# A change to a kernel

A Trainium2 kernel in raw Bass. Each change is traced through the code before it is run; then its result is given, and at the end why.

## The inputs

From the reference program:

~~~python
kernel_name = 'mk_decoder_postln_d2_seqx_r4_151b4e'
~~~

The reference program's inputs, by name, type and shape:

~~~text
x: float32 [16, 128, 512]
ctx_2048: float32 [16, 128, 512]
L0_attn_wq_down: float32 [512, 192]
L0_attn_q_norm_w: float32 [192]
L0_attn_wq_up: float32 [192, 2048]
L0_attn_wq_rope: float32 [192, 1024]
L0_attn_wkv_down: float32 [512, 128]
L0_attn_kv_norm_w: float32 [128]
L0_attn_wkv_up: float32 [128, 4096]
L0_attn_wk_rope: float32 [512, 64]
L0_attn_wo: float32 [2048, 512]
L0_xattn_W_q: float32 [128, 512]
L0_xattn_W_kv: float32 [128, 1024]
L0_xattn_W_out: float32 [512, 128]
L0_xattn_b_out: float32 [128]
L0_ffn_in_gamma: float32 [512]
L0_ffn_in_beta: float32 [512]
L0_ffn_agg_w: float32 [512, 512]
L0_ffn_agg_b: float32 [512]
L0_ffn_pn_gamma: float32 [512]
L0_ffn_pn_beta: float32 [512]
L0_ffn_d1_w: float32 [512, 2048]
L0_ffn_d1_b: float32 [2048]
L0_ffn_d2_w: float32 [2048, 512]
L0_ffn_d2_b: float32 [512]
L0_ffn_bc_w: float32 [512, 512]
L0_ffn_bc_b: float32 [512]
L0_ffn_gate_w: float32 [512, 512]
L0_ffn_gate_b: float32 [512]
L0_ffn_out_gamma: float32 [512]
L0_ffn_out_beta: float32 [512]
L1_attn_Wq: float32 [512, 512]
L1_attn_bq: float32 [512]
L1_attn_Wk: float32 [512, 512]
L1_attn_bk: float32 [512]
L1_attn_Wv: float32 [512, 512]
L1_attn_bv: float32 [512]
L1_attn_Wo: float32 [512, 512]
L1_attn_bo: float32 [512]
L1_xattn_w: float32 [512]
L1_xattn_u: float32 [512]
L1_ffn_w1: float32 [2048, 512]
L1_ffn_w2: float32 [512, 2048]
~~~

## The kernel

This version passes the check below. Parts that the changes do not touch are left out, as marked.

~~~python
from contextlib import ExitStack
import concourse.bass as bass
from concourse import mybir
F32 = mybir.dt.float32
F32R = mybir.dt.float32r
BF16 = mybir.dt.bfloat16
ACT = mybir.ActivationFunctionType
ALU = mybir.AluOpType
X = mybir.AxisListType.X
B, T, D = 16, 128, 512
NC = D // 128
H0, QR, KVR, DN, DR = 16, 192, 128, 128, 64
# ... lines 13 to 17 left out
    def __init__(self, ctx, nc, name, uses, shared=None):
# ... lines 19 to 22 left out
        self.before = {}
# ... lines 24 to 27 left out
        self.after = {u: self.before[u] + parts for u, parts in uses}
# ... lines 29 to 35 left out
class Steps:
    def __init__(self, ctx, nc, name, steps):
        self.sem = ctx.enter_context(nc.semaphore(name))
        self.steps = steps.split()
        self.n = len(self.steps)
        self.given = 0
    def did(self, step):
        assert self.steps[self.given % self.n] == step, (step, self.steps[self.given % self.n])
        self.given += 1
        return self.sem, 1
    def at(self, b, step):
        return b * self.n + self.steps.index(step) + 1
# ... lines 48 to 50 left out
def wait_apart(eng, sem, value, tick):
    eng.wait_ge(sem, value)
    eng.sem_inc(tick, 1)
def reciprocal_deviation(pool, moments, at, steps, b, var, rstd, power, eps, tick, one="eps", two="rstd"):
    wait_apart(pool, moments, at, tick)
# ... lines 56 to 58 left out
def layer0_attention(nc, dram):
    with ExitStack() as ctx:
        def sb(name, shape, dt=F32):
            return ctx.enter_context(nc.sbuf_tensor(name, shape, dt))
        def sem(name):
            return ctx.enter_context(nc.semaphore(name))
# ... lines 65 to 182 left out
        at = Bank(ctx, nc, "at", [("x", 1), ("c", 4), ("p0", 1), ("p1", 1), ("p2", 1), ("p3", 1), ("k0", 1), ("k1", 1)])
# ... lines 184 to 195 left out
        rms_ready = Steps(ctx, nc, "rms_steps", "eps rstd")
# ... lines 197 to 202 left out
        n1_rstd = Steps(ctx, nc, "norm1_rstd_steps", "eps rstd")
# ... lines 204 to 215 left out
        n2_rstd = Steps(ctx, nc, "norm2_rstd_steps", "eps rstd")
# ... lines 217 to 231 left out
        def earlier(b, t, k):
            if t >= k:
                return b, t - k
            return None if isinstance(b, int) and b == 0 else (b - 1, t - k + TX)
# ... lines 236 to 261 left out
        def _(pe):
            def first(b):
                return isinstance(b, int) and b == 0
# ... lines 265 to 439 left out
        def _(act):
# ... lines 441 to 497 left out
            def output(b, h):
                if h == 4:
                    act.wait_ge(ay.filled, ay.full(b, "ya"))
                elif h == 0 and not (isinstance(b, int) and b == 0):
# ... lines 502 to 557 left out
        def _(dve):
            for bank in banks:
                dve.engine_nop().then_inc(bank.drained, START)
            def attn(b, s):
# ... lines 562 to 596 left out
                if s - 2 in SC:
                    g = SC.index(s - 2)
                    dve.wait_ge(a_exp, b * 4 + g + 1)
                    dve.reciprocal(ainv[:, g, :], asum[:, g, :]).then_inc(a_inv, 1)
# ... lines 601 to 620 left out
            def inverse(b, t):
                bank = xs[t % 2]
                dve.wait_ge(bank.drained, bank.read(b, f"s{t}"))
                dve.reciprocal(xinv[:, t % 4:t % 4 + 1], xsum[:, t % 4:t % 4 + 1]).then_inc(x_inv, 1)
# ... lines 625 to 753 left out
def thought(nc, dram, W, ident, identb, tick, tick2):
    with ExitStack() as ctx:
        def sb(name, shape, dt=F32):
            return ctx.enter_context(nc.sbuf_tensor(name, shape, dt))
# ... lines 758 to 782 left out
        with ExitStack() as c:
            act_s = Steps(c, nc, "first_scalar", "tT")
            dve_s = Steps(c, nc, "first_vector", "stats moments normed scaled t th")
            pool_s = Steps(c, nc, "first_gpsimd", "power ones eps rstd")
            pe_s = Steps(c, nc, "first_tensor", "t agg")
# ... lines 788 to 802 left out
            def _(pool):
                pool.memset(power[:], -0.5).then_inc(*pool_s.did("power"))
                pool.memset(ones[:], 1.0).then_inc(*pool_s.did("ones"))
                pool.wait_ge(dve_s.sem, dve_s.at(0, "moments"))
# ... lines 807 to 810 left out
            def _(dve):
                dve.wait_ge(weights_in, 80)
                dve.bn_stats(st[:, 0:6], th[:]).then_inc(*dve_s.did("stats"))
                dve.wait_ge(dve_s.sem, dve_s.at(0, "stats"))
                dve.bn_aggr(st[:, 6:8], st[:, 0:6]).then_inc(*dve_s.did("moments"))
# ... lines 816 to 839 left out
        with ExitStack() as c:
            act_s = Steps(c, nc, "steps_scalar", "g0 g1 w1b g2 w2b g3")
            dve_s = Steps(c, nc, "steps_vector", "stats moments normed scaled t biased "
                          "sum1 mean1 inv1 a10 a11 a12 a13 shift1 diag1 sum2 mean2 inv2 a2 shift2 diag2")
            pool_s = Steps(c, nc, "steps_gpsimd", "eps rstd")
# ... lines 845 to 865 left out
            def _(pool):
                with pool.Fori(0, K_STEPS) as k:
                    reciprocal_deviation(pool, dve_s.sem, dve_s.at(k, "moments"), pool_s, k, st[:, 7:8], rs[:],
                                         power[:], 1e-6, tick)
            @block.vector
            def _(dve):
# ... lines 872 to 881 left out
                with dve.Fori(0, K_STEPS) as k:
                    dve.wait_ge(dy.drained, k * 1 + START)
                    dve.bn_stats(st[:, 0:6], th[:]).then_inc(*dve_s.did("stats"))
                    wait_apart(dve, dve_s.sem, dve_s.at(k, "stats"), tick2)
                    dve.bn_aggr(st[:, 6:8], st[:, 0:6]).then_inc(*dve_s.did("moments"))
# ... lines 887 to 900 left out
                    dve.reciprocal(winv[:], wscale[:]).then_inc(*dve_s.did("inv1"))
                    dve.wait_ge(dve_s.sem, dve_s.at(k, "inv1"))
# ... lines 903 to 919 left out
                    dve.reciprocal(winv[:, 0:1], wscale[:, 0:1]).then_inc(*dve_s.did("inv2"))
                    dve.wait_ge(dve_s.sem, dve_s.at(k, "inv2"))
# ... lines 922 to 1025 left out
        with ExitStack() as c:
            steps = Steps(c, nc, "last_steps", "turned tT bc summed halved")
# ... lines 1028 to 1049 left out
            @block.vector
            def _(dve):
                dve.wait_ge(steps.sem, steps.at(0, "turned"))
                dve.tensor_copy(tT[:].rearrange("p c m -> p (c m)"), tp[:, 0:NC * B]).then_inc(*order["tT"])
                dve.wait_ge(steps.sem, steps.at(0, "bc"))
                dve.tensor_tensor(t[:], ps[0:B, :], small["bcb"][:], ALU.add).then_inc(*order["summed"])
                dve.wait_ge(steps.sem, steps.at(0, "summed"))
                dve.tensor_scalar(t[:], t[:], 0.5, None, ALU.mult).then_inc(*order["halved"])
H1, D1 = 16, 32
def second_layer(nc, dram, W, ident, identb, tick, tick2):
    with ExitStack() as ctx:
        def sb(name, shape, dt=F32):
            return ctx.enter_context(nc.sbuf_tensor(name, shape, dt))
        def sem(name):
            return ctx.enter_context(nc.semaphore(name))
        gate = sb("gate", [128, NC, D])
        wq, wk, wv, wo = (sb(n, [128, NC, D]) for n in ("wq1", "wk1", "wv1", "wo1"))
        rows = {n: sb(n, [128, D]) for n in ("gb", "og", "ob", "bo")}
        cols = {n: sb(n, [128, 4]) for n in ("bq", "bk", "bv", "wu", "ww")}
        causal = sb("causal2", [128, 128])
        power = sb("power2", [128, 1])
        wreset = sb("wreset", [128, NC, T])
        reset = sb("reset", [128, NC, T])
        x2 = sb("x2t", [128, D])
        hb = sb("hbt", [128, D])
        xT = sb("xTt", [128, NC, 128])
        tg = sb("tg", [128, D])
        r3 = sb("r3", [128, D])
        st = sb("st3", [128, 8])
        rs = sb("rs3", [128, 1])
        st4 = sb("st4", [128, 8])
        rs4 = sb("rs4", [128, 1])
        x3b = sb("x3b", [128, D])
        r4 = sb("r4", [128, D])
        x3T = sb("x3Tt", [128, NC, 128])
        qT = sb("qT1", [128, 4, 128])
        kT = sb("kT1", [128, 4, 128])
        v = sb("v1", [128, D])
        p = sb("p1", [128, 4, D])
        pT = sb("pT1", [128, 4, D])
        pmax = sb("pmax", [128, 4, 4])
        psum = sb("psum", [128, 4, 4])
        pinv = sb("pinv", [128, 4, 4])
        oT = sb("oT1", [128, 4, 128])
        x4 = sb("x4", [128, D])
        x4r = sb("x4r", [128, D])
        cx = sb("cx", [128, D])
        kk = sb("kk", [128, D])
        vv = sb("vv", [128, D])
        uk = sb("uk", [128, D])
        on = sb("on", [128, D + 1])
        pn = sb("pn", [128, D + 1])
        qn = sb("qn", [128, D + 1])
        ob_ = sb("obefore", [128, D])
        no = sb("no", [128, D])
        ae = sb("ae", [128, 2, D])
        a2 = sb("a2e2", [128, 2, D])
        r5 = sb("r5", [128, D])
        x5 = sb("x5", [128, D])
        st5 = sb("st5", [128, 8])
        rs5 = sb("rs5", [128, 1])
        sc = sb("sc", [128, 8])
        tq = sb("tq", [128, D])
        hmax = sb("hmax", [128, 4])
        xq = sb("xq", [128, D], BF16)
        xqT = sb("xqT", [128, NC, 128], BF16)
        h = sb("h1", [128, HID])
        hq = sb("hq", [128, HID], BF16)
        hqT = sb("hqT", [128, NH, 128], BF16)
        e = Bank(ctx, nc, "e", [("x2T", 1), ("gate", 1)])
        f = [Bank(ctx, nc, "f0", [("x3T", 1), ("s0", 1), ("p0", 1), ("o", 1), ("y", 1)]),
             Bank(ctx, nc, "f1", [("q", 1), ("s1", 1), ("p1", 1)]),
             Bank(ctx, nc, "f2", [("k", 1), ("s2", 1), ("p2", 1)]),
             Bank(ctx, nc, "f3", [("v", 1), ("s3", 1), ("p3", 1)])]
        kv = Bank(ctx, nc, "kv", [("kT", 1), ("vT", 1)])
        g = [Bank(ctx, nc, "g0", [("wkv", 1), ("h0", 1), ("h2", 1), ("t0", 1), ("t2", 1), ("y", 1)]),
             Bank(ctx, nc, "g1", [("xq", 1), ("h1", 1), ("h3", 1), ("t1", 1), ("t3", 1)])]
        weights_in = sem("second_weights_loaded")
        set_up = sem("recurrence_tables_made")
        x2_in, hb_in, cx_in, stored = sem("x2_loaded"), sem("half_broadcast_loaded"), sem("ctx2_loaded"), sem("out_stored")
# ... lines 1130 to 1136 stand in the diff
        A3 = Steps(ctx, nc, "stage3_scalar", "x4r expo expn")
        P3 = Steps(ctx, nc, "stage3_gpsimd", "uk before wo ev")
        D4 = Steps(ctx, nc, "stage4_vector", "stats moments x5 amax clip inv127 s127 m127 round bound "
                   "hm0 hm1 hm2 hm3 hmax hclip hinv hs127 hm127 hround0 hbound0 hround1 hbound1 scaled stats6 moments6 out")
        A4 = Steps(ctx, nc, "stage4_scalar", "xq g0 g1 g2 g3 hq0 hq1")
        P4 = Steps(ctx, nc, "stage4_gpsimd", "eps rstd eps6 rstd6")
        SLOTS = 9
        def pipeline(eng, stages):
            def iteration(i):
                for s in range(SLOTS):
                    for lead, stage in stages:
                        if not isinstance(i, int) or 0 <= i + lead < B:
                            stage(i + lead, s)
            for i in range(-4, 0):
                iteration(i)
            with eng.Fori(0, B - 4) as i:
                iteration(i)
            for i in range(B - 4, B):
                iteration(i)
        def first(b):
            return isinstance(b, int) and b == 0
        block = ctx.enter_context(nc.Block())
        def row(name, b):
            return dram[name][bass.ds(b, 1)].rearrange("o p n -> (o p) n") if not isinstance(b, int) else dram[name][b]
        @block.sync
        def _(sp):
            names = [(gate, "gate"), (wq, "wq1"), (wk, "wk1"), (wv, "wv1"), (wo, "wo1")]
            sp.dma_start(x2[:], dram["x2"][0]).then_inc(x2_in, 16)
            sp.dma_start(hb[:], dram["hb"][0:1, :].to_broadcast([128, D])).then_inc(hb_in, 16)
            sp.dma_start(cx[:], dram["ctx"][0]).then_inc(cx_in, 16)
            for tile, name in names:
                sp.dma_start(tile[:], dram[name]).then_inc(weights_in, 16)
            for n, tile in rows.items():
                sp.dma_start(tile[:], dram[n].to_broadcast([128, D])).then_inc(weights_in, 16)
# ... lines 1171 to 1177 stand in the diff
                    sp.wait_ge(hb_in, b * 16 + 16)
                    sp.dma_start(hb[:], dram["hb"][bass.ds(b + 1, 1), :].to_broadcast([128, D])).then_inc(hb_in, 16)
            def next_ctx(b, s):
                if s == 1 and not (isinstance(b, int) and b == B - 1):
                    sp.wait_ge(kv.filled, kv.full(b, "vT"))
                    sp.wait_ge(cx_in, b * 16 + 16)
                    sp.dma_start(cx[:], row("ctx", b + 1)).then_inc(cx_in, 16)
            def store(b, s):
                if s == 8:
                    sp.wait_ge(D4.sem, D4.at(b, "out"))
                    sp.dma_start(row("out", b), r5[:]).then_inc(stored, 16)
            pipeline(sp, ((0, store), (1, next_ctx), (3, next_x2)))
            sp.wait_ge(stored, B * 16 + START)
        @block.tensor
        def _(pe):
            def turn(bank, use, b, src, to=None):
                pe.wait_ge(bank.drained, bank.empty(b, use))
                half = src.dtype == BF16
                dst = bank.t[:].bitcast(BF16) if half else bank.t[:]
                for c in range(4):
                    mm = pe.transpose(dst[:, c * 128:(c + 1) * 128], src[:, c * 128:(c + 1) * 128],
                                      identb[:] if half else ident[:])
                mm.then_inc(bank.filled, 1)
            def stage1(b, s):
# ... lines 1202 to 1208 stand in the diff
                    mm.then_inc(e.filled, 1)
            def stage2a(b, s):
                if s == 4:
                    pe.wait_ge(D1_.sem, D1_.at(b, "x3"))
                    turn(f[0], "x3T", b, r3[:])
                if s == 5:
                    pe.wait_ge(f[0].drained, f[0].read(b, "x3T"))
                    for bank, use, w in ((f[1], "q", wq), (f[2], "k", wk)):
                        pe.wait_ge(bank.drained, bank.empty(b, use))
                        for m in range(4):
                            for c in range(NC):
# ... lines 1220 to 1230 stand in the diff
                        pe.wait_ge(f[j].drained, f[j].empty(b, f"s{j}"))
                        r = slice(j * D1, (j + 1) * D1)
                        for m in range(4):
# ... lines 1234 to 1244 stand in the diff
                        for m in range(4):
                            n = (4 * m + j) * D1
# ... lines 1247 to 1253 stand in the diff
                    mm.then_inc(f[0].filled, 1)
            def stage3(b, s):
                if s == 0:
                    pe.wait_ge(D2.sem, D2.at(b, "x4"))
                    turn(kv, "kT", b, x4[:])
                if s == 1:
                    pe.wait_ge(cx_in, b * 16 + 16)
                    turn(kv, "vT", b, cx[:])
            def stage4(b, s):
                if s == 0:
                    pe.wait_ge(D3.sem, D3.at(b, "y"))
                    turn(g[0], "wkv", b, no[:])
                if s == 2:
                    pe.wait_ge(A4.sem, A4.at(b, "xq"))
                    turn(g[1], "xq", b, xq[:])
                if s in (3, 4):
                    if s == 3:
                        pe.wait_ge(g[1].drained, g[1].read(b, "xq"))
                    for n in (2 * s - 6, 2 * s - 5):
                        bank = g[n % 2]
                        pe.wait_ge(bank.drained, bank.empty(b, f"h{n}"))
                        for c in range(NC):
                            mm = pe.matmul(bank.t[:], xqT[:, c, :], W["w1q"][:, c, n * D:(n + 1) * D],
                                           start=(c == 0), stop=(c == NC - 1))
                        mm.then_inc(bank.filled, 1)
                if s == 6:
                    for n in range(4):
                        pe.wait_ge(A4.sem, A4.at(b, f"hq{n // 2}"))
                        turn(g[n % 2], f"t{n}", b, hq[:, n * D:(n + 1) * D])
                if s == 7:
                    pe.wait_ge(g[1].drained, g[1].read(b, "t3"))
                    pe.wait_ge(g[0].drained, g[0].empty(b, "y"))
                    for c in range(NH):
                        mm = pe.matmul(g[0].t[:], hqT[:, c, :], W["w2q"][:, c, :], start=(c == 0), stop=(c == NH - 1))
                    mm.then_inc(g[0].filled, 1)
            pe.wait_ge(weights_in, 14 * 16)
            pipeline(pe, ((1, stage3), (2, stage2b), (3, stage2a), (4, stage1), (0, stage4)))
        @block.scalar
        def _(act):
            def drain(bank, use, b, out, **kw):
                act.wait_ge(bank.filled, bank.full(b, use))
                src = bank.t[:].bitcast(BF16)[:, 0:D] if out.dtype == BF16 else bank.t[:]
                act.activation(out, src, ACT.Copy, **kw).then_inc(bank.drained, 1)
            def flat(t):
                return t.rearrange("p c m -> p (c m)")
# ... lines 1299 to 1311 stand in the diff
                        act.wait_ge(D2.sem, D2.at(b, f"max{j}"))
                        for m in range(4):
                            tile = p[:, j, m * 128:(m + 1) * 128]
# ... lines 1315 to 1322 stand in the diff
                    drain(kv, "kT", b, kk[:])
                if s == 1:
                    if not first(b):
                        act.wait_ge(g[0].drained, g[0].read(b - 1, "wkv"))
                    act.activation(x4r[:], x4[:], ACT.Copy).then_inc(*A3.did("x4r"))
                if s == 2:
                    act.wait_ge(D3.sem, D3.at(b, "e"))
                    act.activation(ae[:], ae[:], ACT.Exp).then_inc(*A3.did("expo"))
                    act.wait_ge(D3.sem, D3.at(b, "e2"))
                    act.activation(a2[:], a2[:], ACT.Exp).then_inc(*A3.did("expn"))
            def stage4(b, s):
                if s == 2:
                    act.wait_ge(D4.sem, D4.at(b, "bound"))
                    act.activation(xq[:], tq[:], ACT.Copy, bias=-MAGIC).then_inc(*A4.did("xq"))
                    drain(g[1], "xq", b, flat(xqT[:]))
                if s == 4:
                    for n in range(4):
                        act.wait_ge(g[n % 2].drained, g[n % 2].read(b, f"h{n}"))
                        act.activation(h[:, n * D:(n + 1) * D], h[:, n * D:(n + 1) * D], ACT.Gelu_apprx_tanh)\
                            .then_inc(*A4.did(f"g{n}"))
                if s == 6:
                    for n in range(2):
                        act.wait_ge(D4.sem, D4.at(b, f"hbound{n}"))
                        act.activation(hq[:, n * HID // 2:(n + 1) * HID // 2], h[:, n * HID // 2:(n + 1) * HID // 2], ACT.Copy,
# ... lines 1347 to 1353 stand in the diff
            pool.memset(power[:], -0.5).then_inc(*cst.did("power"))
            pool.memset(causal[:], 0.0).then_inc(*cst.did("causal"))
            pool.memset(reset[:], 0.0).then_inc(*cst.did("reset"))
            pool.memset(on[:, 0:1], 0.0).then_inc(*cst.did("w"))
            pool.memset(pn[:, 0:1], 0.0)
            pool.memset(qn[:, 0:1], 0.0).then_inc(*cst.did("z"))
            pool.wait_ge(cst.sem, cst.at(0, "z"))
            pool.affine_select(out=causal[:], in_=causal[:], compare_op=ALU.is_ge, fill=MASKED, base=0,
                               pattern=[[-1, 128]], channel_multiplier=1).then_inc(*cst.did("mask"))
            pool.memset(reset[:, :, 0:1], NEVER).then_inc(*cst.did("r"))
            pool.wait_ge(weights_in, 14 * 16)
            pool.wait_ge(cst.sem, cst.at(0, "r"))
            pool.tensor_tensor(wreset[:], reset[:], cols["ww"][:].rearrange("p (c o) -> p c o", o=1)
                               .to_broadcast([128, NC, T]), ALU.add).then_inc(*cst.did("resets"))
# ... lines 1368 to 1383 stand in the diff
                if s == 4:
                    pool.wait_ge(D1_.sem, D1_.at(b, "x3"))
# ... lines 1386 to 1400 stand in the diff
                if s == 0:
                    pool.wait_ge(kv.drained, kv.read(b, "kT"))
                    pool.tensor_tensor(uk[:].rearrange("p (c t) -> p c t", c=NC), kk[:].rearrange("p (c t) -> p c t", c=NC),
                                       cols["wu"][:].rearrange("p (c o) -> p c o", o=1).to_broadcast([128, NC, T]),
                                       ALU.add).then_inc(*P3.did("uk"))
                if s == 1:
                    pool.wait_ge(D3.sem, D3.at(b, "on"))
                    pool.tensor_tensor(ob_[:], on[:, 0:D], reset[:].rearrange("p c t -> p (c t)"), ALU.add)\
                        .then_inc(*P3.did("before"))
                    pool.wait_ge(P3.sem, P3.at(b, "before"))
                    pool.tensor_tensor(a2[:, 0, :].rearrange("p (c t) -> p c t", c=NC),
                                       ob_[:].rearrange("p (c t) -> p c t", c=NC),
                                       cols["ww"][:].rearrange("p (c o) -> p c o", o=1).to_broadcast([128, NC, T]),
                                       ALU.add).then_inc(*P3.did("wo"))
                if s == 3:
                    pool.wait_ge(A3.sem, A3.at(b, "expo"))
                    pool.tensor_tensor(uk[:], ae[:, 1, :], vv[:], ALU.mult).then_inc(*P3.did("ev"))
            def stage4(b, s):
                if s == 0:
                    reciprocal_deviation(pool, D4.sem, D4.at(b, "moments"), P4, b, st5[:, 7:8], rs5[:], power[:], 1e-5,
                                         tick, "eps", "rstd")
                if s == 7:
                    reciprocal_deviation(pool, D4.sem, D4.at(b, "moments6"), P4, b, st5[:, 7:8], rs5[:], power[:], 1e-5,
                                         tick, "eps6", "rstd6")
            pipeline(pool, ((0, stage4), (1, stage3), (2, stage2b), (3, stage1b), (3, stage2a), (4, stage1)))
        @block.vector
        def _(dve):
            for bank in [e, *f, kv, *g]:
                dve.engine_nop().then_inc(bank.drained, START)
            dve.engine_nop().then_inc(stored, START)
            dve.wait_ge(weights_in, 14 * 16)
            dve.wait_ge(set_up, 1)
            def wide(ap):
                return ap.rearrange("p (c t) -> p c t", c=4)
            def each(ap):
                return ap.rearrange("p (c o) -> p c o", o=1).to_broadcast([128, 4, 128])
            def moments(steps, b, tile, stats, one, two):
                dve.bn_stats(stats[:, 0:6], tile).then_inc(*steps.did(one))
                wait_apart(dve, steps.sem, steps.at(b, one), tick2)
                dve.bn_aggr(stats[:, 6:8], stats[:, 0:6]).then_inc(*steps.did(two))
# ... lines 1441 to 1450 stand in the diff
                        dve.wait_ge(f[0].filled, f[0].full(b - 1, "x3T"))
                        dve.wait_ge(P2.sem, P2.at(b - 1, "x3b"))
                    dve.scalar_tensor_tensor(r3[:], tg[:], 1.0, hb[:], ALU.add, ALU.mult).then_inc(*D1_.did("gsum"))
                    after(D1_, b, "gsum")
# ... lines 1455 to 1471 stand in the diff
                if s == 5:
                    for bank, use, out, bias in ((f[1], "q", qT, "bq"), (f[2], "k", kT, "bk")):
                        dve.wait_ge(bank.filled, bank.full(b, use))
                        dve.tensor_tensor(out[:], wide(bank.t[:]), each(cols[bias][:]), ALU.add).then_inc(bank.drained, 1)
                if s == 6:
                    for j in range(4):
                        dve.wait_ge(f[j].filled, f[j].full(b, f"s{j}"))
                        dve.scalar_tensor_tensor(wide(p[:, j, :]), wide(f[j].t[:]), float(D1) ** -0.5, spread(causal[:], 4),
                                                 ALU.mult, ALU.add).then_inc(f[j].drained, 1)
# ... lines 1481 to 1501 stand in the diff
                        dve.wait_ge(A3.sem, A3.at(b - 1, "x4r"))
                    dve.tensor_scalar(x4[:], r4[:], st4[:, 6:7], rs4[:, 0:1], ALU.subtract, ALU.mult).then_inc(*D2.did("x4"))
            def stage3(b, s):
                if s == 0:
                    dve.wait_ge(kv.drained, kv.read(b, "kT"))
                    dve.tensor_tensor_scan(on[:, 1:D + 1], wreset[:].rearrange("p c t -> p (c t)"), kk[:], NEVER,
                                           ALU.add, ALU.max).then_inc(*D3.did("on"))
                if s == 1:
                    dve.wait_ge(kv.filled, kv.full(b, "vT"))
                    dve.tensor_copy(vv[:], kv.t[:]).then_inc(kv.drained, 1)
                if s == 2:
                    dve.wait_ge(P3.sem, P3.at(b, "before"))
                    if not first(b):
                        dve.wait_ge(g[0].filled, g[0].full(b - 1, "wkv"))
                    dve.tensor_tensor(no[:], ob_[:], uk[:], ALU.max).then_inc(*D3.did("no"))
                    after(D3, b, "no")
                    dve.tensor_tensor(ae[:, 0, :], ob_[:], no[:], ALU.subtract).then_inc(*D3.did("a"))
                    dve.tensor_tensor(ae[:, 1, :], uk[:], no[:], ALU.subtract).then_inc(*D3.did("e"))
                    dve.wait_ge(P3.sem, P3.at(b, "wo"))
                    dve.tensor_tensor(a2[:, 0, :], a2[:, 0, :], on[:, 1:D + 1], ALU.subtract).then_inc(*D3.did("a2"))
                    dve.tensor_tensor(a2[:, 1, :], kk[:], on[:, 1:D + 1], ALU.subtract).then_inc(*D3.did("e2"))
                if s == 3:
                    dve.wait_ge(A3.sem, A3.at(b, "expn"))
                    dve.tensor_tensor(kk[:], a2[:, 1, :], vv[:], ALU.mult).then_inc(*D3.did("e2v"))
                    after(D3, b, "e2v")
                    dve.tensor_tensor_scan(pn[:, 1:D + 1], a2[:, 0, :], kk[:], 0.0, ALU.mult, ALU.add)\
                        .then_inc(*D3.did("p"))
                    dve.tensor_tensor_scan(qn[:, 1:D + 1], a2[:, 0, :], a2[:, 1, :], 0.0, ALU.mult, ALU.add)\
                        .then_inc(*D3.did("q"))
                if s == 4:
                    after(D3, b, "q")
                    dve.tensor_tensor(no[:], ae[:, 0, :], pn[:, 0:D], ALU.mult).then_inc(*D3.did("ap"))
                    after(D3, b, "ap")
                    dve.wait_ge(P3.sem, P3.at(b, "ev"))
                    dve.tensor_tensor(no[:], no[:], uk[:], ALU.add).then_inc(*D3.did("num"))
                    dve.tensor_tensor(kk[:], ae[:, 0, :], qn[:, 0:D], ALU.mult).then_inc(*D3.did("aq"))
                    after(D3, b, "aq")
                    dve.tensor_tensor(kk[:], kk[:], ae[:, 1, :], ALU.add).then_inc(*D3.did("den"))
                if s == 5:
                    after(D3, b, "den")
                    dve.reciprocal(kk[:], kk[:]).then_inc(*D3.did("inv"))
                    after(D3, b, "inv")
                    dve.tensor_tensor(no[:], no[:], kk[:], ALU.mult).then_inc(*D3.did("y"))
            def stage4(b, s):
                def scales(n, steps):
                    top, clip, inv, s127, m127 = steps
                    k = slice(n, n + 1)
                    after(D4, b, top)
                    dve.tensor_scalar(sc[:, k], sc[:, k], 1e-5, None, ALU.max).then_inc(*D4.did(clip))
                    after(D4, b, clip)
                    dve.reciprocal(sc[:, n + 1:n + 2], sc[:, k]).then_inc(*D4.did(inv))
                    after(D4, b, inv)
                    dve.tensor_scalar(sc[:, n + 2:n + 3], sc[:, n + 1:n + 2], 127.0, None, ALU.mult).then_inc(*D4.did(s127))
                    dve.tensor_scalar(sc[:, n + 3:n + 4], sc[:, k], 1.0 / 127.0, None, ALU.mult).then_inc(*D4.did(m127))
                def quantise(tile, out, n, steps):
                    m127, rnd, bound = steps
                    after(D4, b, m127)
                    dve.tensor_scalar(out, tile, sc[:, n + 2:n + 3], MAGIC, ALU.mult, ALU.add).then_inc(*D4.did(rnd))
                    after(D4, b, rnd)
                    dve.tensor_scalar(out, out, MAGIC + 127.0, MAGIC - 128.0, ALU.min, ALU.max).then_inc(*D4.did(bound))
                def chunk_maximum(n):
                    dve.wait_ge(A4.sem, A4.at(b, f"g{n}"))
                    dve.tensor_reduce(hmax[:, n:n + 1], h[:, n * D:(n + 1) * D], X, ALU.max, apply_absolute_value=True)\
                        .then_inc(*D4.did(f"hm{n}"))
                if s == 0:
                    dve.wait_ge(g[0].filled, g[0].full(b, "wkv"))
                    dve.wait_ge(A3.sem, A3.at(b, "x4r"))
                    dve.tensor_tensor(x5[:], g[0].t[:], x4r[:], ALU.add).then_inc(g[0].drained, 1)
                    dve.wait_ge(g[0].drained, g[0].read(b, "wkv"))
                    moments(D4, b, x5[:], st5, "stats", "moments")
                if s == 1:
                    dve.wait_ge(P4.sem, P4.at(b, "rstd"))
                    dve.tensor_scalar(x5[:], x5[:], st5[:, 6:7], rs5[:, 0:1], ALU.subtract, ALU.mult).then_inc(*D4.did("x5"))
                    after(D4, b, "x5")
                    dve.tensor_reduce(sc[:, 0:1], x5[:], X, ALU.max, apply_absolute_value=True).then_inc(*D4.did("amax"))
                    scales(0, "amax clip inv127 s127 m127".split())
                    quantise(x5[:], tq[:], 0, "m127 round bound".split())
                if s in (3, 4):
                    for n in (2 * s - 6, 2 * s - 5):
                        bank = g[n % 2]
# ... lines 1582 to 1598 left out
                if s == 7:
# ... lines 1600 to 1606 left out
                    moments(D4, b, r5[:], st5, "stats6", "moments6")
# ... lines 1608 to 1610 left out
            pipeline(dve, ((0, stage4), (1, stage3), (2, stage2b), (3, stage1b), (3, stage2a), (4, stage1)))
def build(nc, dram):
    layer0_attention(nc, dram)
    with ExitStack() as ctx:
        def sb(name, shape, dt=F32):
            return ctx.enter_context(nc.sbuf_tensor(name, shape, dt))
# ... lines 1617 to 1620 left out
        tick = ctx.enter_context(nc.semaphore("gpsimd_waits2"))
# ... lines 1622 to 1633 left out
        thought(nc, dram, W, ident, identb, tick, tick2)
        second_layer(nc, dram, W, ident, identb, tick, tick2)
# ... lines 1636 to 1691 left out
~~~

## The check

Each version is built for the chip and then run in the instruction-level simulator with its race detector on. The run must end, and the outputs must be finite and agree with the reference within bounds. A version can fail by a data race, a semaphore race, a deadlock, NaN or inf, wrong values, a read of memory that it has not written, or a refusal by the build. The simulator fills memory that was never written with NaN and refuses most reads of bytes that still belong to an earlier tile. The race detector takes semaphore waits and drains, with what follows from them, as order. Queue order serves between TensorE's matmuls and transposes, except in the row-tile case below; on another engine it does not order a compute instruction's write after an earlier compute instruction's read, whatever the distance. It also counts as data races, when nothing orders them, two engines on one PSUM bank and 32-partition quadrant, reads included; two matmuls from different row tiles of one tiling mode into one bank and quadrant; and two Pool instructions in which different Q7 cores both read or both write the same 16 partitions, the cores being counted from each operand's start partition. A wait on an engine's compute instruction covers its earlier compute instructions. Most reads of SBUF or PSUM bytes last written under another tensor's name are refused, padding included.

## Change 1, to the kernel above

~~~diff
--- before.py
+++ after.py
@@ -1130,7 +1130,7 @@
         D1_ = Steps(ctx, nc, "stage1_vector", "gsum mixed stats moments normed x2sum stats3 moments3 x3")
         A1 = Steps(ctx, nc, "stage1_scalar", "tanh")
         P1 = Steps(ctx, nc, "stage1_gpsimd", "epsf rstdf og ob eps3 rstd3")
-        D2 = Steps(ctx, nc, "stage2_vector", "max0 max1 max2 max3 inv0 inv1 inv2 inv3 stats moments x4")
+        D2 = Steps(ctx, nc, "stage2_vector", "max0 max1 max2 max3 inv stats moments x4")
         A2 = Steps(ctx, nc, "stage2_scalar", "exp0 exp1 exp2 exp3")
         P2 = Steps(ctx, nc, "stage2_gpsimd", "x3b norm0 norm1 norm2 norm3 eps rstd")
         D3 = Steps(ctx, nc, "stage3_vector", "on no a e a2 e2 e2v p q ap num aq den inv y")
@@ -1171,7 +1171,7 @@
             for n, tile in cols.items():
                 sp.dma_start(tile[:], dram[n]).then_inc(weights_in, 16)
             def next_x2(b, s):
-                if s == 1 and not (isinstance(b, int) and b == B - 1):
+                if s == 2 and not (isinstance(b, int) and b == B - 1):
                     sp.wait_ge(D1_.sem, D1_.at(b, "x2sum"))
                     sp.wait_ge(x2_in, b * 16 + 16)
                     sp.dma_start(x2[:], row("x2", b + 1)).then_inc(x2_in, 16)
@@ -1202,7 +1202,7 @@
                 if s == 5:
                     pe.wait_ge(x2_in, b * 16 + 16)
                     turn(e, "x2T", b, x2[:])
-                if s == 6:
+                if s == 7:
                     pe.wait_ge(e.drained, e.read(b, "x2T"))
                     for c in range(NC):
                         mm = pe.matmul(e.t[:], xT[:, c, :], gate[:, c, :], start=(c == 0), stop=(c == NC - 1))
@@ -1220,11 +1220,11 @@
                                 mm = pe.matmul(bank.t[:, m * 128:(m + 1) * 128], w[:, c, m * 128:(m + 1) * 128],
                                                x3T[:, c, :], start=(c == 0), stop=(c == NC - 1))
                         mm.then_inc(bank.filled, 1)
+                if s == 6:
                     pe.wait_ge(f[3].drained, f[3].empty(b, "v"))
                     for c in range(NC):
                         mm = pe.matmul(f[3].t[:], x3T[:, c, :], wv[:, c, :], start=(c == 0), stop=(c == NC - 1))
                     mm.then_inc(f[3].filled, 1)
-                if s == 6:
                     pe.wait_ge(f[1].drained, f[1].read(b, "q"))
                     pe.wait_ge(f[2].drained, f[2].read(b, "k"))
                     for j in range(4):
@@ -1234,11 +1234,11 @@
                             mm = pe.matmul(f[j].t[:, m * 128:(m + 1) * 128], qT[r, m, :], kT[r, m, :], start=True, stop=True)
                         mm.then_inc(f[j].filled, 1)
             def stage2b(b, s):
-                if s in (0, 1):
-                    for j in (2 * s, 2 * s + 1):
+                if s in (1, 2):
+                    for j in (2 * s - 2, 2 * s - 1):
                         pe.wait_ge(P2.sem, P2.at(b, f"norm{j}"))
                         turn(f[j], f"p{j}", b, p[:, j, :])
-                if s == 1:
+                if s == 2:
                     pe.wait_ge(f[0].drained, f[0].empty(b, "o"))
                     for j in range(4):
                         pe.wait_ge(f[j].drained, f[j].read(b, f"p{j}"))
@@ -1247,7 +1247,7 @@
                             mm = pe.matmul(f[0].t[j * D1:(j + 1) * D1, m * 128:(m + 1) * 128], v[:, n:n + D1],
                                            pT[:, j, m * 128:(m + 1) * 128], start=True, stop=True)
                     mm.then_inc(f[0].filled, 1)
-                if s == 2:
+                if s == 3:
                     pe.wait_ge(f[0].drained, f[0].read(b, "o"))
                     for c in range(NC):
                         mm = pe.matmul(f[0].t[:], oT[:, c, :], wo[:, c, :], start=(c == 0), stop=(c == NC - 1))
@@ -1299,13 +1299,13 @@
             def stage1(b, s):
                 if s == 5:
                     drain(e, "x2T", b, flat(xT[:]))
-                if s == 6:
+                if s == 7:
                     act.wait_ge(e.drained, e.read(b, "gate"))
                     act.activation(tg[:], tg[:], ACT.Tanh, scale=0.5).then_inc(*A1.did("tanh"))
             def stage2a(b, s):
                 if s == 4:
                     drain(f[0], "x3T", b, flat(x3T[:]))
-                if s == 5:
+                if s == 6:
                     drain(f[3], "v", b, v[:])
                 if s == 7:
                     for j in range(4):
@@ -1315,8 +1315,8 @@
                             ex = act.activation(tile, tile, ACT.Exp, bias=pmax[:, j, m:m + 1], accum_out=psum[:, j, m:m + 1])
                         ex.then_inc(*A2.did(f"exp{j}"))
             def stage2b(b, s):
-                if s in (0, 1):
-                    for j in (2 * s, 2 * s + 1):
+                if s in (1, 2):
+                    for j in (2 * s - 2, 2 * s - 1):
                         drain(f[j], f"p{j}", b, pT[:, j, :])
             def stage3(b, s):
                 if s == 0:
@@ -1347,7 +1347,7 @@
                                        bias=-MAGIC).then_inc(*A4.did(f"hq{n}"))
                     for n in (0, 2):
                         drain(g[0], f"t{n}", b, flat(hqT[:, 4 * n:4 * n + 4, :]))
-            pipeline(act, ((0, stage4), (1, stage3), (2, stage2b), (3, stage2a), (4, stage1)))
+            pipeline(act, ((1, stage3), (2, stage2b), (3, stage2a), (4, stage1), (0, stage4)))
         @block.gpsimd
         def _(pool):
             cst = Steps(ctx, nc, "constants_gpsimd", "power causal reset w z mask r resets")
@@ -1368,16 +1368,16 @@
             pool.wait_ge(cst.sem, cst.at(0, "resets"))
             pool.sem_inc(set_up, 1)
             def stage1(b, s):
-                if s == 7:
+                if s == 8:
                     reciprocal_deviation(pool, D1_.sem, D1_.at(b, "moments"), P1, b, st[:, 7:8], rs[:], power[:], 1e-6,
                                          tick, "epsf", "rstdf")
-                if s == 8:
+            def stage1b(b, s):
+                if s == 0:
                     pool.wait_ge(D1_.sem, D1_.at(b, "normed"))
                     pool.tensor_tensor(r3[:], r3[:], rows["og"][:], ALU.mult).then_inc(*P1.did("og"))
                     pool.wait_ge(P1.sem, P1.at(b, "og"))
                     pool.tensor_tensor(r3[:], r3[:], rows["ob"][:], ALU.add).then_inc(*P1.did("ob"))
-            def stage1b(b, s):
-                if s == 1:
+                if s == 2:
                     reciprocal_deviation(pool, D1_.sem, D1_.at(b, "moments3"), P1, b, st[:, 7:8], rs[:], power[:], 1e-5,
                                          tick, "eps3", "rstd3")
             def stage2a(b, s):
@@ -1386,15 +1386,15 @@
                     if not first(b):
                         pool.wait_ge(f[0].drained, f[0].read(b - 1, "y"))
                     pool.tensor_tensor(x3b[:], r3[:], rows["bo"][:], ALU.add).then_inc(*P2.did("x3b"))
-                if s == 7:
+                if s == 8:
+                    wait_apart(pool, D2.sem, D2.at(b, "inv"), tick)
                     for j in range(4):
-                        wait_apart(pool, D2.sem, D2.at(b, f"inv{j}"), tick)
                         for m in range(4):
                             tile = p[:, j, m * 128:(m + 1) * 128]
                             op = pool.tensor_scalar(tile, tile, pinv[:, j, m:m + 1], 1.0, ALU.mult, ALU.mult)
                         op.then_inc(*P2.did(f"norm{j}"))
             def stage2b(b, s):
-                if s == 2:
+                if s == 3:
                     reciprocal_deviation(pool, D2.sem, D2.at(b, "moments"), P2, b, st4[:, 7:8], rs4[:], power[:], 1e-5,
                                          tick)
             def stage3(b, s):
@@ -1441,10 +1441,10 @@
             def after(steps, b, step):
                 dve.wait_ge(steps.sem, steps.at(b, step))
             def stage1(b, s):
-                if s == 6:
+                if s == 7:
                     dve.wait_ge(e.filled, e.full(b, "gate"))
                     dve.tensor_tensor(tg[:], e.t[:], rows["gb"][:], ALU.add).then_inc(e.drained, 1)
-                if s == 7:
+                if s == 8:
                     dve.wait_ge(A1.sem, A1.at(b, "tanh"))
                     dve.wait_ge(hb_in, b * 16 + 16)
                     if not first(b):
@@ -1455,17 +1455,17 @@
                     dve.tensor_tensor(r3[:], r3[:], x2[:], ALU.add).then_inc(*D1_.did("mixed"))
                     after(D1_, b, "mixed")
                     moments(D1_, b, r3[:], st, "stats", "moments")
-                if s == 8:
+            def stage1b(b, s):
+                if s == 0:
                     dve.wait_ge(P1.sem, P1.at(b, "rstdf"))
                     dve.tensor_scalar(r3[:], r3[:], st[:, 6:7], rs[:, 0:1], ALU.subtract, ALU.mult)\
                         .then_inc(*D1_.did("normed"))
-            def stage1b(b, s):
-                if s == 1:
+                if s == 2:
                     dve.wait_ge(P1.sem, P1.at(b, "ob"))
                     dve.tensor_tensor(r3[:], r3[:], x2[:], ALU.add).then_inc(*D1_.did("x2sum"))
                     after(D1_, b, "x2sum")
                     moments(D1_, b, r3[:], st, "stats3", "moments3")
-                if s == 2:
+                if s == 3:
                     dve.wait_ge(P1.sem, P1.at(b, "rstd3"))
                     dve.tensor_scalar(r3[:], r3[:], st[:, 6:7], rs[:, 0:1], ALU.subtract, ALU.mult).then_inc(*D1_.did("x3"))
             def stage2a(b, s):
@@ -1481,21 +1481,20 @@
                         dve.wait_ge(f[j].drained, f[j].read(b, f"s{j}"))
                         dve.tensor_reduce(pmax[:, j, :], wide(p[:, j, :]), X, ALU.max, negate=True)\
                             .then_inc(*D2.did(f"max{j}"))
-                if s == 7:
-                    for j in range(4):
-                        dve.wait_ge(A2.sem, A2.at(b, f"exp{j}"))
-                        dve.reciprocal(pinv[:, j, :], psum[:, j, :]).then_inc(*D2.did(f"inv{j}"))
+                if s == 8:
+                    dve.wait_ge(A2.sem, A2.at(b, "exp3"))
+                    dve.reciprocal(pinv[:], psum[:]).then_inc(*D2.did("inv"))
             def stage2b(b, s):
-                if s == 1:
+                if s == 2:
                     dve.wait_ge(f[0].filled, f[0].full(b, "o"))
                     dve.tensor_tensor(oT[:], wide(f[0].t[:]), each(cols["bv"][:]), ALU.add).then_inc(f[0].drained, 1)
-                if s == 2:
+                if s == 3:
                     dve.wait_ge(f[0].filled, f[0].full(b, "y"))
                     dve.wait_ge(P2.sem, P2.at(b, "x3b"))
                     dve.tensor_tensor(r4[:], f[0].t[:], x3b[:], ALU.add).then_inc(f[0].drained, 1)
                     dve.wait_ge(f[0].drained, f[0].read(b, "y"))
                     moments(D2, b, r4[:], st4, "stats", "moments")
-                if s == 3:
+                if s == 4:
                     dve.wait_ge(P2.sem, P2.at(b, "rstd"))
                     if not first(b):
                         dve.wait_ge(kv.filled, kv.full(b - 1, "kT"))
~~~

### Trace

1. Hunks in diff order.
 - D2 loses inv0..inv3 and gains one `inv`, so n goes from 11 to 8.
 - `next_x2` (SP, x2 and hb): s 1 to 2.
 - PE gate matmul (bank e): s 6 to 7.
 - PE v matmul (f3): s 5 to 6, ahead of the scores.
 - PE stage2b (f0..f3): p turns at s 1,2; o at 2; y at 3.
 - ACT: tanh at 7, v drain at 6, p drains at 1,2. stage4 goes last in its pipeline.
 - Pool: epsf/rstdf at 8; og/ob move to stage1b s 0; eps3 at 2; norms at 8 behind one `inv` wait; stage2b at 3.
 - DVE: tg at 7; gsum..moments at 8; normed in stage1b s 0; x2sum at 2; x3 at 3; one reciprocal of psum into pinv at 8; o at 2; y at 3; x4 at 4.

2. Do the `did` assertions hold?
 - D1_, iteration -4, b=0: gsum mixed stats moments at s 8. Iteration -3: normed (b=0) at 0, x2sum stats3 moments3 at 2, x3 at 3, then gsum for b=1 at 8. The cycle is the declared one.
 - P1: epsf rstdf (8), og ob (0), eps3 rstd3 (2).
 - D2 for one b: max0..3 at 6, inv at 8, then in the next iteration stats moments at 3 and x4 at 4. The next batch's max comes at 6, after x4.
 - P2: x3b at 4, norms at 8, eps rstd at 3 of the next iteration, before the next x3b at 4.
 - Leads of stage1b (3) and stage2b (2) name the same batch one iteration after leads 4 and 3. The last trips drop b=16 on every engine alike.
 - D2 values: inv is b*8+5 and x4 is b*8+8. Both users call `at`, so no stale constant remains. All assertions hold.

3. SP. `next_x2` for b waits x2sum(b), then loads b+1. Iteration -3: x2sum(0) is given at DVE s 2, x2 row 1 is loaded, and PE stage1 b=1 at s 5 waits x2_in 32. mixed(b) and the PE turn of b precede x2sum(b): x2sum follows mixed, and mixed follows tanh, which follows the gate matmul. hb was read by gsum, also earlier. Closed.

4. Bank e. PE at s 7 waits `e.read(b, "x2T")`, met by ACT at s 5. DVE adds at 7, ACT does tanh at 7, DVE does gsum at 8. Does the tg write of b race the gsum read of b-1? `after(D1_, b, "gsum")` closed that read. Does xT for b overwrite what gate(b-1) reads? ACT waits for e filled by x2T(b), issued after that matmul, and the Trainium skill's TensorE page says MATMULs complete in program order. Closed.

5. f3 and slot 6. PE issues v, then the scores; score 3 waits `f[3].empty(b, "s3")`, which needs ACT's v drain. PE's stage4 turns t0..t3 follow that. ACT at s 6 now runs stage2a (v drain) and then stage4 (hq, t0, t2). With stage4 still first, ACT would wait for t0 while PE waited for v; the reordering avoids that cycle. DVE runs stage4 first at s 6, but PE's v and scores need only q/k drained at DVE s 5. Row tile 3 enters f3 only after v is drained, so no two row tiles meet in one bank. x3T is rewritten after f0's next x3T fill, and v[:] after f3's next v fill; both fills come behind the old PE reads.

6. Can ACT's new order close a cycle with DVE, which keeps stage4 first?
 - s 2: ACT waits D3 e and e2 (DVE stage3 s 2), drains p2 and p3, then does xq after D4 bound (DVE s 1). PE turns p2,p3, does o after the drains, then turns xq. DVE's o add follows its own stage3. No cycle.
 - s 3: PE does y after oT (DVE s 2), then h0,h1 after xqT (ACT s 2). DVE drains h first, then e2v after expn (ACT s 2), then y, then x3 after rstd3 (Pool s 2).
 - s 4: PE turns x3T after x3 (DVE s 3), then h2,h3. ACT drains x3T, then does the gelus. DVE's x4 needs rstd (Pool s 3) and x4r(b-1) (ACT s 1).
 - s 7: PE does gate, then y. ACT does exps after max (DVE s 6), then tanh after DVE's tg add. DVE first does the y addition, whose inputs come from s 6. No edge returns to ACT s 7.
 - s 8: DVE takes exp3, then tanh. Pool takes inv, norms, then moments.
 - s 0: Pool takes D4 moments, kT, then normed; DVE supplies them in the order stage4, stage3, stage1b, with rstdf already given at Pool s 8.
 - s 1: PE vT, p0, p1; norms are from s 8. ACT's x4r waits for wkv drained at DVE s 0.
 Lines 1582 to 1598 and 1600 to 1606 are left out. They are DVE stage4 work the change does not touch; the printed A4 waits show h work before hq at s 6.

7. The merged reciprocal. `pinv[:]` and `psum[:]` are both [128, 4, 4] SBUF F32, legal on DVE. ACT's sixteen accum_out writes fill psum, and a wait on exp3 covers the earlier exps. Pool's inv wait carries that order onward to p.
 Could ACT overwrite psum for b+1 under the reciprocal? exp0(b+1) waits max0(b+1), issued by DVE after inv(b), and a wait covers earlier ones.
 Could pinv(b+1) overwrite values the norms of b still read? DVE at s 4 waits `D2`'s partner P2 rstd(b), which Pool gives after norm3(b). inv(b+1) is at s 8 of that same iteration. Closed. The removed `tick` increments meet no printed wait.

8. stage2b buffers. p(b+1) is rewritten after s_j fills, behind PE's turns of p(b). pT is rewritten after the next p fill, behind o. oT is written after o(b) fills, behind y(b-1).
 Does r4(b) overwrite what x4(b-1) reads on the same DVE queue? It waits f0 full y(b); PE at s 3 is behind its kT(b-1) turn at s 0, which waited x4(b-1). That orders it, and st4 too. rs4 is written after moments(b), behind x4(b-1).
 x3b(b) waits y(b-1) drained, now at s 3 with x3b at s 4: right order, no cycle.

9. stage1b buffers. stats3 rewrites st after normed read it: x2sum waited P1 ob, which follows og and so normed. eps3 writes rs after moments3, same chain. The next gsum writes r3, st and later rs after full(b-1, "x3T") and x3b(b-1), both behind x3(b-1). Closed.

10. kk, whose ordering might have leaned on slots. ACT's kT drain for b writes kk while D3 y(b-1) at DVE s 5 reads it. x4(b) at s 4 does not cover it. In mid-run and in the prologue, PE at s 6 waits for q drained by DVE at s 5 after stage3. In iteration 13, where stage2a is gone, the exact slot of t3's drain is in the left-out lines, but PE at s 7 waits `g[1].read(b, "t3")`. The change moves none of those waits; the kT fill at s 0 still follows them. tq is likewise covered by the A4 waits for the chunk maxima, which come after xq on ACT.

11. Weighing. No fault was found. The nearest danger was a cycle through v, t0 and f3 at slot 6, closed by `pipeline(act, ((1, stage3), ..., (0, stage4)))`. The riskiest new access is the whole-tile write of pinv, closed by `dve.wait_ge(P2.sem, P2.at(b, "rstd"))`. The forecast is that the version ends cleanly with unchanged values; the remaining doubt is in the left-out stage4 lines.

Verdict before the run: it passes the check (chance of passing: 91 in 100).

### Result

The version passed the check.

## Why change 1 passed

A near version deadlocked:

~~~text
DeadlockException: Deadlock detected!
simulate(): machine quiescent with 39 timeline(s) still parked — deadlock:
  core 0 I-6362: parked on SemWait { wait: SyncWait { sync_type: semaphore, id: 195, ant_name: Some("f2_drained"), wait_mode: sem_ge_reg, wait_value: None, wait_reg: Some("PE_tmp_6354") }, receive_overhead_ns: 29 }
  core 0 I-7251: parked on SemWait { wait: SyncWait { sync_type: semaphore, id: 202, ant_name: Some("g1_filled"), wait_mode: sem_ge_reg, wait_value: None, wait_reg: Some("Activation_tmp_7248") }, receive_overhead_ns: 8 }
[cut]
~~~

From that version to this one:

~~~diff
--- before.py
+++ after.py
@@ -1348,5 +1348,5 @@
                     for n in (0, 2):
                         drain(g[0], f"t{n}", b, flat(hqT[:, 4 * n:4 * n + 4, :]))
-            pipeline(act, ((0, stage4), (1, stage3), (2, stage2b), (3, stage2a), (4, stage1)))
+            pipeline(act, ((1, stage3), (2, stage2b), (3, stage2a), (4, stage1), (0, stage4)))
         @block.gpsimd
         def _(pool):
~~~

The easiest place to break is the order of work on ACT within one slot. The change moves the turns of p2 and p3, and the `o` matmuls, from slot 1 to slot 2, where ACT's `drain(g[1], "xq", ...)` already stood. PE runs stage2b before stage4: it turns p2 and p3, waits `f[j].read(b, f"p{j}")` for `o`, and only then turns xq into g1.

In the near version ACT ran stage4 first. It waited for g1 to be filled while the drains of f2 and f3 that PE needed stood behind it on ACT. The message fits: PE is parked on `f2_drained`, likely at the `o` matmuls' wait for p2, and ACT on `g1_filled`. The only printed ACT wait on g1's fill is the xq drain. Both waits are on registers, which fits the `Fori` loop, and stage4 first runs at i = 0.

`pipeline(act, ((1, stage3), (2, stage2b), (3, stage2a), (4, stage1), (0, stage4)))` puts the p drains ahead of xq, matching PE's order. The old kernel could keep stage4 first because p and `o` were finished in slot 1, and v was drained in slot 5. The rule comes from the code: two in-order instruction streams must not each wait for work queued behind the other's wait.

On a chip. No chip run of this version is shown, and a pass in the simulator leaves that open.

The trace in hindsight. The forecast was right. Step 6 decided it: at s 2 ACT "drains p2 and p3, then does xq", and PE "does o after the drains, then turns xq". With step 11's pipeline line, that closes the real cycle.

Step 11 is false where it says "The nearest danger was a cycle through v, t0 and f3 at slot 6". Slot 2 comes first, through p2, xq, f2 and g1, as the message shows. The slot 6 cycle of step 5 also follows from the code under the old ACT order, but it would be met later; not run. Two details of step 6 are wrong, without effect on the verdict: at s 0 the kT that Pool waits for is drained by ACT, not supplied by DVE, and at s 7 the sum that DVE's stage4 takes comes from PE's y matmul in that same slot; only that matmul's inputs come from s 6.

Steps 6, 10 and 11 lean on the left-out DVE stage4 lines. The pass settles that doubt for the simulator only.

To carry over. When work moves to another slot of a software pipeline, list for each pair of engines every wait in the slot it joins, in stage order, and check that the two engines do not each wait for work queued behind the other's wait.
